# A change to a kernel

A Trainium2 kernel in raw Bass. Each change is traced through the code before it is run; then its result is given, and at the end why.

## The inputs

From the reference program:

~~~python
kernel_name = 'mk_recurrent_d2_jaxref_r8_3e0e69'
~~~

The reference program's inputs, by name, type and shape:

~~~text
L0_attn_x: float32 [8, 512, 128]
L0_attn_Wq: float32 [128, 128]
L0_attn_bq: float32 [128]
L0_attn_Wk: float32 [128, 128]
L0_attn_bk: float32 [128]
L0_attn_Wv: float32 [128, 128]
L0_attn_bv: float32 [128]
L0_attn_Wo: float32 [128, 128]
L0_attn_bo: float32 [128]
L0_ffn_ln_w: float32 [128]
L0_ffn_ln_b: float32 [128]
L0_ffn_router_w: float32 [128, 8]
L0_ffn_gate_w: float32 [8, 128, 256]
L0_ffn_up_w: float32 [8, 128, 256]
L0_ffn_down_w: float32 [8, 256, 128]
L0_ffn_sh_gate: float32 [128, 256]
L0_ffn_sh_up: float32 [128, 256]
L0_ffn_sh_down: float32 [256, 128]
L1_attn_W_in: float32 [128, 256]
L1_attn_conv_w: float32 [256, 1, 4]
L1_attn_conv_b: float32 [256]
L1_attn_W_x: float32 [256, 40]
L1_attn_W_dt: float32 [8, 256]
L1_attn_b_dt: float32 [256]
L1_attn_A_log: float32 [256, 16]
L1_attn_D: float32 [256]
L1_attn_W_out: float32 [256, 128]
L1_ffn_w_gate: int32 [384, 128]
L1_ffn_w_up: int32 [384, 128]
L1_ffn_w_down: int32 [128, 384]
~~~

## The kernel

This version passes the check below. Parts that the changes do not touch are left out, as marked.

~~~python
import concourse.bass as bass
from concourse import mybir
from contextlib import ExitStack
def attention_moe_mamba_ffn(nc, t, out):
    fp32 = mybir.dt.float32
    i32 = mybir.dt.int32
    u32 = mybir.dt.uint32
    ALU = mybir.AluOpType
    ACT = mybir.ActivationFunctionType
    X = mybir.AxisListType.X
    ds = bass.ds
    P = 128
    NB, L, D = t["x"].shape
    TPB = L // P
    NT = NB * TPB
    NE = t["router"].shape[1]
    I = t["gate"].shape[2]
    KI = I // P
    SLOT_TILES = NT + NE
    LN_EPS = 1e-5
    DI = t["W_in"].shape[1]
# ... lines 22 to 31 left out
    with ctx:
        def sb(name, shape, dt=fp32):
            return ctx.enter_context(nc.sbuf_tensor(name, shape, dt))
        def sem(name):
            return ctx.enter_context(nc.semaphore(name))
        xs_dram = nc.dram_tensor("xs_dram", [SLOT_TILES * P, D], fp32, kind="Internal").ap()
        ys_dram = nc.dram_tensor("ys_dram", [SLOT_TILES * P, D], fp32, kind="Internal").ap()
        bt_dram = nc.dram_tensor("bt_dram", [NB, NS, L], fp32, kind="Internal").ap()
        x_all = sb("x_all", [P, NT, D])
        res_all = sb("res_all", [P, NT, D])
        xnT_all = sb("xnT_all", [P, NB * L])
        nfT_all = sb("nfT_all", [P, NB * L])
        nf_all = sb("nf_all", [P, NT, D])
        vo_all = sb("vo_all", [P, NT, D])
        attn_all = sb("attn_all", [P, NT, D])
        const = sb("const", [P, t["const"].shape[1]])
        psum = ctx.enter_context(nc.psum_tensor("psum", [P, 8, 512], fp32))
        stats = sb("stats", [P, NT, 6])
# ... lines 50 to 54 left out
        W_dt = sb("W_dt", [P, DI])
        b_dt = sb("b_dt", [P, KH])
        A = sb("A", [P, KH, NS])
# ... lines 58 to 65 left out
        def sb(name, shape, dt=fp32):
            return layer0.enter_context(nc.sbuf_tensor(name, shape, dt))
# ... lines 68 to 73 left out
        Wv = sb("Wv", [P, D])
        WoT = sb("WoT", [P, D])
        Wvo = sb("Wvo", [P, D])
        vobias = sb("vobias", [P, D])
        cols = sb("cols", [P, 5])
        rows = sb("rows", [P, 3, D])
        router = sb("router", [P, NE])
        ident = const[:, 0:P]
        lower = const[:, P:2 * P]
        ones = const[:, 2 * P:3 * P]
        thr = const[:, 3 * P:3 * P + NT]
        slot_tile = const[:, 3 * P + NT:3 * P + NT + SLOT_TILES]
        eidx = const[:, 3 * P + NT + SLOT_TILES:3 * P + NT + SLOT_TILES + NE]
        bank = [psum[:, i, :] for i in range(8)]
        s_passed = sem("waits_passed")
        def alone(eng):
            eng.sem_inc(s_passed, 1)
        s_w = sem("weights_loaded")
        s_we = sem("attention_and_expert_weights_loaded")
        s_lw = sem("layer1_weights_loaded")
        s_x = [sem(f"x_loaded_{i}") for i in range(NB)]
        mean_r = sb("mean_r", [P, NT])
        rstd1 = sb("rstd1", [P, NT])
# ... lines 97 to 103 stand in the diff
            link(nc.vector.tensor_tensor(mean, me, mo, ALU.add))
            link(nc.vector.tensor_scalar(mean, mean, 0.5, None, ALU.mult))
            link(nc.vector.tensor_tensor(tmp, me, mo, ALU.subtract))
            link(nc.vector.tensor_tensor(tmp, tmp, tmp, ALU.mult))
            link(nc.vector.tensor_tensor(var, st[:, :, 2], st[:, :, 5], ALU.add))
            link(nc.vector.tensor_scalar(var, var, 1.0 / D, None, ALU.mult))
            link(nc.vector.scalar_tensor_tensor(var, tmp, 0.25, var, ALU.mult, ALU.add))
# ... lines 111 to 140 stand in the diff
                for b in range(NB):
                    sp.dma_start(x_all[:, b * TPB:(b + 1) * TPB, :],
                                 t["x"][b].rearrange("(j p) d -> p j d", p=P)).then_inc(s_x[b], 16)
                sp.wait_ge(s_w, 16 * 12)
                for dst, src in [(WqT[:, :], t["WqT"]), (WkT[:, :], t["WkT"]),
                                 (shgu[:, 0:I], t["sh_gate"]), (shgu[:, I:2 * I], t["sh_up"]),
                                 (shdown[:, :, :], t["sh_down"].rearrange("(k p) h -> p k h", p=P)),
                                 (gu[:, :, 0:I], t["gate"].rearrange("e h i -> h e i")),
                                 (gu[:, :, I:2 * I], t["up"].rearrange("e h i -> h e i")),
                                 (down[:, :, :, :], t["down"].rearrange("e (k p) h -> p e k h", p=P))]:
                    sp.dma_start(dst, src).then_inc(s_we, 16)
                sp.wait_ge(s_zero, 1)
                z4 = xs_dram.rearrange("(a p r) d -> a p (r d)", a=4, p=P)
# ... lines 154 to 159 stand in the diff
                         (router[:, :], t["router"])]
                loads += [(cols[:, i:i + 1], t[n].rearrange("(p a) -> p a", a=1))
                          for i, n in enumerate(("bq", "bk", "ln_w", "ln_b", "bv"))]
                loads += [(rows[:, i, :], t[n].rearrange("(a d) -> a d", a=1).to_broadcast([P, D]))
# ... lines 164 to 227 stand in the diff
                def link(ins):
# ... lines 229 to 348 stand in the diff
                link(nc.vector.tensor_tensor_scan(cum[:, :, :].rearrange("p e j -> p (e j)"),
                                                  cnt[:, :, :].rearrange("p e j -> p (e j)"),
                                                  cnt[:, :, :].rearrange("p e j -> p (e j)"),
                                                  0.0, ALU.add, ALU.bypass))
                link(nc.vector.tensor_tensor(slot[:, :, :], tot[:, :, None].to_broadcast([P, NE, NT]),
                                             thr[:, None, :].to_broadcast([P, NE, NT]), ALU.is_gt))
                link(nc.vector.tensor_reduce(ntile[:, :], slot[:, :, :], X, ALU.add))
                link(nc.vector.tensor_tensor_scan(tend[:, :], ntile[:, :], ntile[:, :], 0.0, ALU.add, ALU.bypass))
                link(nc.vector.tensor_tensor(base[:, :], tend[:, :], ntile[:, :], ALU.subtract))
                link(nc.vector.tensor_scalar(base[:, :], base[:, :], float(P), None, ALU.mult))
                link(nc.vector.tensor_tensor(base[:, :], base[:, :], cum[:, :, NT - 1], ALU.subtract))
# ... lines 360 to 373 left out
        with ExitStack() as ph:
            def sb3(name, shape, dt=fp32):
                return ph.enter_context(nc.sbuf_tensor(name, shape, dt))
            q_w = sb3("q_w", [P, L])
            k_w = sb3("k_w", [P, L])
            T2 = sb3("T2", [P, 2, L])
            T1 = sb3("T1", [P, 2, L])
            U = sb3("U", [P, L])
            W = sb3("W", [P, 2, L])
            PR = sb3("PR", [P, 2, L])
            PT = sb3("PT", [P, 2, TPB, P])
            wmax = sb3("wmax", [P, TPB])
            nbias = sb3("nbias", [P, TPB])
            rsum = sb3("rsum", [P, TPB])
            rinv = sb3("rinv", [P, TPB])
# ... lines 389 to 403 stand in the diff
            block = ph.enter_context(nc.Block())
            @block.gpsimd
# ... lines 406 to 426 stand in the diff
                    pe.wait_ge(S["shh"], at(b, "shh", 0))
                    nc.tensor.matmul(bank[5], WqT[:, :], xnT_all[:, ds(b * L, L)], start=True, stop=True)\
                        .then_inc(S["q_ps"], 1)
                    nc.tensor.matmul(bank[6], WkT[:, :], xnT_all[:, ds(b * L, L)], start=True, stop=True)\
                        .then_inc(S["k_ps"], 1)
                def scores(b, j):
                    if j == 0:
                        pe.wait_ge(S["q_sb"], at(b, "q_sb", 1))
                        pe.wait_ge(S["k_sb"], at(b, "k_sb", 1))
                    pe.wait_ge(S["u"], at(b, "u", j + 1 - 2))
                    nc.tensor.matmul(bank[j % 2], q_w[:, j * P:(j + 1) * P], k_w[:, :], start=True, stop=True)\
                        .then_inc(S["s_ps"], 1)
                def round_(b, more):
# ... lines 440 to 454 left out
                    def values(j):
                        w("pT_sb", j + 1)
                        if j == 0:
                            w("attn", 0)
                        for c in range(TPB):
                            ins = nc.tensor.matmul(bank[4][:, j * P:(j + 1) * P], PT[:, j % 2, c, :],
                                                   vo_all[:, ds(b * TPB + c, 1), :],
                                                   start=(c == 0), stop=(c == TPB - 1))
                        ins.then_inc(S["o_ps"], 1)
# ... lines 464 to 497 left out
            def _(act):
                def keys(b):
                    act.wait_ge(S["k_ps"], at(b, "k_ps", 1))
                    act.wait_ge(S["s_ps"], at(b, "s_ps", 0))
                    nc.scalar.activation(k_w[:, :], bank[6], ACT.Identity, bias=cols[:, 1:2]).then_inc(S["k_sb"], 1)
                def round_(b, more):
                    def w(n, c):
                        act.wait_ge(S[n], at(b, n, c))
                    def tanhs(j):
                        w("s_ps", j + 1)
                        w("u", j + 1 - 2)
                        nc.scalar.activation(T2[:, j % 2, :], bank[j % 2], ACT.Tanh, scale=0.5).then_inc(S["t2"], 1)
                        w("w", j + 1 - 2)
                        nc.scalar.activation(T1[:, j % 2, :], bank[j % 2], ACT.Tanh).then_inc(S["t1"], 1)
                    def probs(j):
# ... lines 513 to 516 left out
                        nc.scalar.activation(PR[:, j % 2, :], W[:, j % 2, :], ACT.Exp, bias=nbias[:, j:j + 1],
                                             scale=0.1, accum_out=rsum[:, j:j + 1]).then_inc(S["p"], 1)
                    def turned(j):
                        w("pT_ps", j + 1)
                        w("o_ps", j + 1 - 2)
                        nc.scalar.activation(PT[:, j % 2, :, :], bank[2 + j % 2].rearrange("p (c s) -> p c s", s=P),
                                             ACT.Copy).then_inc(S["pT_sb"], 1)
                    def shared(k):
                        w("shg_ps", k + 1)
                        w("sha", k)
                        nc.scalar.activation(sht[:, :], bank[5], ACT.Tanh, scale=0.5).then_inc(S["sht"], 1)
# ... lines 528 to 548 left out
            def _(dve):
                def attended(b):
                    dve.wait_ge(S["rinv"], at(b, "rinv", 1))
                    dve.wait_ge(S["o_ps"], at(b, "o_ps", TPB))
                    nc.vector.tensor_tensor(attn_all[:, ds(b * TPB, TPB), :],
                                            bank[4].rearrange("p (j d) -> p j d", d=D),
                                            rinv[:, :, None].to_broadcast([P, TPB, D]), ALU.mult).then_inc(S["attn"], 1)
                def queries(b):
                    dve.wait_ge(S["q_ps"], at(b, "q_ps", 1))
                    dve.wait_ge(S["s_ps"], at(b, "s_ps", 0))
                    nc.vector.tensor_scalar(q_w[:, :], bank[5], cols[:, 0:1], None, ALU.add).then_inc(S["q_sb"], 1)
                def round_(b, first, more):
                    def w(n, c):
                        dve.wait_ge(S[n], at(b, n, c))
                    def theta(j):
# ... lines 564 to 571 left out
                        nc.vector.scalar_tensor_tensor(W[:, j % 2, :], T1[:, j % 2, :], 1.5, U[:, :],
                                                       ALU.mult, ALU.add).then_inc(S["w"], 1)
                        w("w", j + 1)
                        w("nb", j + 1 - TPB)
                        nc.vector.tensor_reduce(wmax[:, j:j + 1], W[:, j % 2, :], X, ALU.max).then_inc(S["mx"], 1)
# ... lines 577 to 600 left out
                    nc.vector.tensor_tensor(res_all[:, ds(b * TPB, TPB), :], res_all[:, ds(b * TPB, TPB), :],
                                            bank[7].rearrange("p (j d) -> p j d", d=D), ALU.add).then_inc(S["res"], 1)
                    w("p", TPB)
                    w("attn", 0)
                    nc.vector.reciprocal(rinv[:, :], rsum[:, :]).then_inc(S["rinv"], 1)
# ... lines 606 to 611 left out
        with ExitStack() as ph:
            def sb4(name, shape, dt=fp32):
                return ph.enter_context(nc.sbuf_tensor(name, shape, dt))
# ... lines 615 to 624 left out
            S = {n: sem("p4_" + n) for n in names}
            s_in = [sem(f"p4_slots_loaded_{i}") for i in range(UN)]
            s_out = [sem(f"p4_slots_stored_{i}") for i in range(UN)]
            gu_flat = gu[:, :, :].rearrange("p e i -> p (e i)")
            down_flat = down[:, :, :, :].rearrange("p e k d -> p (e k d)")
            def at(r, n, c):
                return (r + 1) * names[n] + c
            def slots(dram, r, u):
                return dram[ds((r * UN + u) * P, P), :]
            block = ph.enter_context(nc.Block())
            @block.sync
            def _(sp):
                for u in range(UN):
                    sp.dma_start(xs_t[:, u, :], slots(xs_dram, 0, u)).then_inc(s_in[u], 16)
# ... lines 639 to 653 left out
                with sp.Fori(0, ROUNDS - 1) as r:
                    for u in range(UN):
                        sp.wait_ge(S["xT_ps"], at(r, "xT_ps", u + 1))
                        sp.dma_start(xs_t[:, u, :], slots(xs_dram, r + 1, u)).then_inc(s_in[u], 16)
# ... lines 658 to 665 left out
            def _(pool):
                for n, per in names.items():
                    pool.sem_inc(S[n], per)
                for u in range(UN):
                    pool.sem_inc(s_out[u], 16)
            @block.tensor
            def _(pe):
                def turn_x(r, u):
                    pe.wait_ge(s_in[u % UN], 16 * (r + u // UN + 1))
                    pe.wait_ge(S["xT"], at(r, "xT", u + 1 - 2))
                    nc.tensor.transpose(bank[u % 2][:, 0:P], xs_t[:, u % UN, :], ident).then_inc(S["xT_ps"], 1)
# ... lines 677 to 730 left out
            def _(act):
                def x_out(r, u):
                    act.wait_ge(S["xT_ps"], at(r, "xT_ps", u + 1))
                    act.wait_ge(S["gu_ps"], at(r, "gu_ps", u + 1 - 2))
                    nc.scalar.activation(xT[:, u % 2, :], bank[u % 2][:, 0:P], ACT.Copy).then_inc(S["xT"], 1)
                def tanh(r, u):
                    act.wait_ge(S["gu_ps"], at(r, "gu_ps", u + 1))
                    act.wait_ge(S["ha"], at(r, "ha", u + 1 - 2))
                    nc.scalar.activation(th[:, u % 2, :], bank[2 + u % 2][:, 0:I], ACT.Tanh, scale=0.5)\
                        .then_inc(S["th"], 1)
                x_out(0, 0)
                x_out(0, 1)
                with act.Fori(0, ROUNDS - 1) as r:
                    for u in range(UN):
                        tanh(r, u)
                        x_out(r, u + 2)
                for u in range(UN):
                    tanh(ROUNDS - 1, u)
                    if u + 2 < UN:
                        x_out(ROUNDS - 1, u + 2)
            @block.vector
            def _(dve):
                def hidden(r, u):
                    dve.wait_ge(S["th"], at(r, "th", u + 1))
                    dve.wait_ge(S["hm"], at(r, "hm", u))
                    nc.vector.scalar_tensor_tensor(ha[:, :], th[:, u % 2, :], 1.0, bank[2 + u % 2][:, 0:I],
                                                   ALU.add, ALU.mult).then_inc(S["ha"], 1)
# ... lines 758 to 781 left out
        with ExitStack() as ph:
            def sb5(name, shape, dt=fp32):
                return ph.enter_context(nc.sbuf_tensor(name, shape, dt))
            NQ = 2 * TPB
            moe_w = sb5("moe_w", [P, 2, TPB, D])
            pos_w = sb5("pos_w5", [P, 2, TPB], u32)
# ... lines 788 to 799 left out
            s_diag = sem("p5_tap_diagonals")
            s_taps = sem("p5_taps_ps")
            s_pw = [sem(f"p5_pos_ready_{i}") for i in range(2)]
            s_moe = [sem(f"p5_gathered_{i}") for i in range(2)]
            s_amin = sem("p5_A_bounded")
            s_aexp = sem("p5_A_exp")
            names = {n: 2 for n in ("gp", "gt", "gg", "sg", "x1", "xn", "xT_ps", "xT")}
            names |= {"bn": 1, "mv": 7, "var": 1, "std": 1, "rs": 1}
            S = {n: sem("p5_" + n) for n in names}
            def at(r, n, c):
                return (r + 1) * names[n] + c
            block = ph.enter_context(nc.Block())
            @block.gpsimd
            def _(pool):
                for n, per in names.items():
                    pool.sem_inc(S[n], per)
                with pool.Fori(0, NB // 2) as r:
                    for i in range(2):
                        pool.wait_ge(S["gp"], at(r, "gp", i + 1 - 2))
                        nc.gpsimd.tensor_copy(pos_w[:, i, :], pos[:, ds((r * 2 + i) * TPB, TPB)]).then_inc(s_pw[i], 1)
                        pool.wait_ge(s_pw[i], r + 1)
                        alone(pool)
                        for j in range(TPB):
                            pool.indirect_dma_start(
                                moe_w[:, i, j, :], None, ys_dram,
                                bass.IndirectOffsetOnAxis(ap=pos_w[:, i, j:j + 1], axis=0)).then_inc(s_moe[i], 16)
            @block.tensor
            def _(pe):
                pe.wait_ge(s_diag, 1)
                for h in range(KH):
                    for k in range(TAPS):
                        ins = nc.tensor.matmul(bank[2 + h][:, k * P:(k + 1) * P], ones, tapdiag[:, h, k, :],
                                               start=True, stop=True)
                ins.then_inc(s_taps, 1)
                with pe.Fori(0, NB // 2) as r:
                    for i in range(2):
                        pe.wait_ge(S["xn"], at(r, "xn", i + 1))
                        pe.wait_ge(S["xT"], at(r, "xT", i + 1 - 2))
                        for j in range(TPB):
                            ins = nc.tensor.transpose(bank[i][:, j * P:(j + 1) * P], xn1[:, i, j, :], ident)
                        ins.then_inc(S["xT_ps"], 1)
            @block.scalar
            def _(act):
                act.wait_ge(s_amin, 1)
                nc.scalar.activation(A[:, :, :], A[:, :, :], ACT.Exp).then_inc(s_aexp, 1)
                def turned(r, i):
                    act.wait_ge(S["xT_ps"], at(r, "xT_ps", i + 1))
                    nc.scalar.activation(xn1T_all[:, ds((r * 2 + i) * L, L)], bank[i], ACT.Copy).then_inc(S["xT"], 1)
                def round_(r, first):
                    for i in range(2):
                        act.wait_ge(S["gp"], at(r, "gp", i + 1))
                        act.wait_ge(S["gg"], at(r, "gg", i + 1 - 2))
                        nc.scalar.activation(gt[:, i, :], gp[:, i, :], ACT.Tanh, scale=0.5).then_inc(S["gt"], 1)
# ... lines 853 to 855 left out
                    act.wait_ge(S["var"], at(r, "var", 1))
                    act.wait_ge(S["rs"], at(r, "rs", 0))
                    nc.scalar.activation(std1[:, :], var1[:, :], ACT.Sqrt).then_inc(S["std"], 1)
# ... lines 859 to 864 left out
            def _(dve):
# ... lines 866 to 889 left out
                def norm(r):
                    dve.wait_ge(S["std"], at(r, "std", 1))
                    nc.vector.reciprocal(rs1[:, :], std1[:, :]).then_inc(S["rs"], 1)
                    dve.wait_ge(S["rs"], at(r, "rs", 1))
                    for i in range(2):
                        dve.wait_ge(S["xT_ps"], at(r, "xT_ps", i + 1 - 2))
# ... lines 896 to 899 left out
                        ins.then_inc(S["xn"], 1)
# ... lines 901 to 922 left out
                    def link(ins):
                        n[0] += 1
                        ins.then_inc(S["mv"], 1)
                        dve.wait_ge(S["mv"], at(r, "mv", n[0]))
                    mean_var(dve, link, mean1[:, :], var1[:, :], tmp1[:, :], st_w)
                    nc.vector.tensor_scalar(var1[:, :], var1[:, :], LN_EPS, None, ALU.add).then_inc(S["var"], 1)
# ... lines 929 to 946 left out
        with ExitStack() as ph:
            def sb6(name, shape, dt=fp32):
                return ph.enter_context(nc.sbuf_tensor(name, shape, dt))
            NP = NS // 2
# ... lines 951 to 955 left out
            def B_pair(q):
                half = Bbc if q < NP // 2 else Bbc2
# ... lines 958 to 989 left out
            def at(b, n, c):
                return (b + 2) * names[n] + c
# ... lines 992 to 1002 left out
            block = ph.enter_context(nc.Block())
            @block.sync
            def _(sp):
# ... lines 1006 to 1027 left out
            def _(pool):
# ... lines 1029 to 1093 left out
            def _(pe):
# ... lines 1095 to 1178 left out
            def _(act):
                act.wait_ge(s_set, 1)
                def decays(b, p, q):
                    if q == 0:
                        act.wait_ge(S["delta"], at(b, "delta", 1))
                    for h in range(KH):
                        i = 2 * q + h
                        act.wait_ge(S["scan"], at(b, "scan", i + 1 - RA))
                        for k in range(2):
                            ins = nc.scalar.activation(dA[:, i % RA, k, 1:L], delta[:, p, h, 1:L], ACT.Exp,
                                                       scale=A[:, h, 2 * q + k:2 * q + k + 1])
# ... lines 1190 to 1270 left out
            def _(dve):
# ... lines 1272 to 1372 left out
~~~

## The check

Each version is built for the chip and then run in the instruction-level simulator with its race detector on. The run must end, and the outputs must be finite and agree with the reference within bounds. A version can fail by a data race, a semaphore race, a deadlock, NaN or inf, wrong values, a read of memory that it has not written, or a refusal by the build. The simulator fills memory that was never written with NaN and refuses most reads of bytes that still belong to an earlier tile.

## Change 1, to the kernel above

~~~diff
--- before.py
+++ after.py
@@ -97,7 +97,6 @@
         rstd12 = sb("rstd12", [P, NT])
         score = sb("score", [P, NT])
         pos = sb("pos", [P, NT], u32)
-        logits = sb("logits", [P, NT, NE])
         guoff = sb("guoff", [P, SLOT_TILES], i32)
         def mean_var(dve, link, mean, var, tmp, st):
             me, mo = st[:, :, 1], st[:, :, 4]
@@ -111,30 +110,52 @@
         with ExitStack() as ph:
             def sb1(name, shape, dt=fp32):
                 return ph.enter_context(nc.sbuf_tensor(name, shape, dt))
-            var = sb1("var", [P, NT])
+            sumsq = sb1("sumsq", [P, NT])
             tmp = sb1("tmp", [P, NT])
-            std = sb1("std", [P, NT])
-            xn_w = sb1("xn_w", [P, TPB, D])
-            z_w = sb1("z_w", [P, TPB, D])
-            zw_w = sb1("zw_w", [P, TPB, D])
-            xnT_w = sb1("xnT_w", [P, L])
-            nfT_w = sb1("nfT_w", [P, L])
+            dif = sb1("dif", [P, NT])
+            std = sb1("std", [P, 2, NT])
+            eps = sb1("eps", [P, 1])
+            z_w = sb1("z_w", [P, 2, TPB, D])
             zeros = sb1("zeros", [P, SLOT_TILES * D // 4])
             bvb = sb1("bvb", [P, P])
-            names = {"xn_done": 1, "z_done": 1, "xT_ps": 1, "zT_ps": 1, "xnT_w_done": 1, "nfT_w_done": 1,
-                     "vo_ps": 1, "logit_ps": 1, "vo_done": 1, "logit_done": 1, "xnT_copied": 1,
-                     "xn_copied": 1, "nfT_copied": 1, "zw": 1, "nf": 1}
-            S = {n: sem("p1_" + n) for n in names}
+            top = sb1("top", [P, NT])
+            half = sb1("half", [P, NT])
+            eq = sb1("eq", [P, NT, NE])
+            first = sb1("first", [P, NT])
+            onehot = sb1("onehot", [P, NE, NT])
+            cnt = sb1("cnt", [P, NE, NT])
+            cum = sb1("cum", [P, NE, NT])
+            big = sb1("big", [P, SLOT_TILES, NE])
+            tot = sb1("tot", [P, NE])
+            ntile = sb1("ntile", [P, NE])
+            tend = sb1("tend", [P, NE])
+            base = sb1("base", [P, NE])
+            slot = sb1("slot", [P, NE, NT])
+            posf = sb1("posf", [P, NT])
+            exf = sb1("exf", [P, SLOT_TILES])
+            S = {n: sem("p1_" + n) for n in
+                 ("xn", "z", "xT_ps", "zT_ps", "xnT", "nfT", "vo_ps", "vo", "logit_ps", "top", "half", "score",
+                  "nf_ps", "xs")}
             s_dve = sem("p1_dve_step")
-            s_var = sem("p1_var_ready")
+            s_var = sem("p1_variance_ready")
             s_std = sem("p1_std_ready")
+            s_eps = sem("p1_eps_set")
+            s_rs = sem("p1_rstd_ready")
             s_zero = sem("p1_zeros_ready")
             s_zd = sem("p1_slots_zeroed")
+            s_ones = sem("p1_bv_ones")
             s_bvb = sem("p1_bv_broadcast")
             s_wvo = sem("p1_wvo_ps")
             s_wvo_sb = sem("p1_wvo_sb")
-            def at(b, n, c=1):
-                return (b + 1) * names[n] + c
+            s_vob = sem("p1_vo_bias_ready")
+            s_oh = sem("p2_onehot_ready")
+            s_cnt = sem("p2_counts_ps")
+            bX, bZ, bV, bN, bL = (0, 1), (2, 3), 4, (5, 7), 6
+            def tiles(b):
+                return range(b * TPB, (b + 1) * TPB)
+            def cols4(i):
+                return slice((i % TPB) * P, (i % TPB + 1) * P)
+            logit = bank[bL][:, 0:NT * NE].rearrange("p (j e) -> p j e", e=NE)
             block = ph.enter_context(nc.Block())
             @block.sync
             def _(sp):
@@ -154,6 +175,66 @@
                 for a in range(4):
                     sp.dma_start(z4[a], zeros[:, :]).then_inc(s_zd, 16)
                 sp.wait_ge(s_zd, 64)
+            @block.gpsimd
+            def _(pool):
+                nc.gpsimd.memset(eps[:, :], LN_EPS).then_inc(s_eps, 1)
+                nc.gpsimd.memset(bvb[:, :], 1.0).then_inc(s_ones, 1)
+                nc.gpsimd.memset(zeros[:, :], 0.0).then_inc(s_zero, 1)
+                nc.gpsimd.memset(W_dt[:, :], 0.0)
+                pool.wait_ge(s_ones, 1)
+                pool.wait_ge(s_w, 16 * 12)
+                nc.gpsimd.tensor_scalar(bvb[:, :], bvb[:, :], cols[:, 4:5], None, ALU.mult).then_inc(s_bvb, 1)
+            @block.tensor
+            def _(pe):
+                def turn_x(b):
+                    pe.wait_ge(S["xn"], b + 1)
+                    pe.wait_ge(S["xnT"], b + 1 - 2) if b >= 2 else None
+                    for i in tiles(b):
+                        ins = nc.tensor.transpose(bank[bX[b % 2]][:, cols4(i)], res_all[:, i, :], ident)
+                    ins.then_inc(S["xT_ps"], 1)
+                def turn_z(b):
+                    pe.wait_ge(S["z"], b + 1)
+                    pe.wait_ge(S["nfT"], b + 1 - 2) if b >= 2 else None
+                    for i in tiles(b):
+                        ins = nc.tensor.transpose(bank[bZ[b % 2]][:, cols4(i)], z_w[:, b % 2, i % TPB, :], ident)
+                    ins.then_inc(S["zT_ps"], 1)
+                def values(b):
+                    pe.wait_ge(S["xnT"], b + 1)
+                    pe.wait_ge(S["vo"], b) if b else None
+                    for i in tiles(b):
+                        ins = nc.tensor.matmul(bank[bV][:, cols4(i)], xnT_all[:, i * P:(i + 1) * P], Wvo[:, :],
+                                               start=True, stop=True)
+                    ins.then_inc(S["vo_ps"], 1)
+                def route(b):
+                    pe.wait_ge(S["nfT"], b + 1)
+                    for i in tiles(b):
+                        ins = nc.tensor.matmul(logit[:, i, :], nfT_all[:, i * P:(i + 1) * P], router[:, :],
+                                               start=True, stop=True)
+                    ins.then_inc(S["logit_ps"], 1)
+                def turn_back(b):
+                    pe.wait_ge(S["xs"], b + 1 - 2) if b >= 2 else None
+                    for i in tiles(b):
+                        ins = nc.tensor.transpose(bank[bN[b % 2]][:, cols4(i)], nfT_all[:, i * P:(i + 1) * P], ident)
+                    ins.then_inc(S["nf_ps"], 1)
+                pe.wait_ge(s_w, 16 * 12)
+                nc.tensor.matmul(bank[bN[1]][:, 0:D], Wv[:, :], WoT[:, :], start=True, stop=True)
+                pe.wait_ge(s_bvb, 1)
+                nc.tensor.matmul(bank[bN[1]][:, D:2 * D], bvb[:, :], WoT[:, :], start=True, stop=True).then_inc(s_wvo, 1)
+                for b in range(NB + 1):
+                    if b < NB:
+                        turn_x(b)
+                        turn_z(b)
+                    if b == 0:
+                        pe.wait_ge(s_wvo_sb, 1)
+                        pe.wait_ge(s_vob, 1)
+                        continue
+                    values(b - 1)
+                    route(b - 1)
+                    turn_back(b - 1)
+                pe.wait_ge(s_oh, 1)
+                oh = onehot[:, :, :].rearrange("p e j -> p (e j)")
+                nc.tensor.matmul(bank[0][:, 0:NE * NT], ones, oh, start=True, stop=True)
+                nc.tensor.matmul(bank[1][:, 0:NE * NT], lower, oh, start=True, stop=True).then_inc(s_cnt, 1)
             @block.scalar
             def _(act):
                 loads = [(const[:, :], t["const"]), (Wv[:, :], t["Wv"]), (WoT[:, :], t["WoT"]),
@@ -164,64 +245,43 @@
                           for i, n in enumerate(("bo", "ln_w", "ln_b"))]
                 for dst, src in loads:
                     act.dma_start(dst, src).then_inc(s_w, 16)
+                def turned_x(b):
+                    act.wait_ge(S["xT_ps"], b + 1)
+                    nc.scalar.activation(xnT_all[:, b * L:(b + 1) * L], bank[bX[b % 2]], ACT.Copy).then_inc(S["xnT"], 1)
+                def turned_z(b):
+                    act.wait_ge(S["zT_ps"], b + 1)
+                    nc.scalar.activation(nfT_all[:, b * L:(b + 1) * L], bank[bZ[b % 2]], ACT.Identity,
+                                         bias=cols[:, 3:4], scale=cols[:, 2:3]).then_inc(S["nfT"], 1)
+                def half_scores(b):
+                    act.wait_ge(S["top"], b + 1)
+                    nc.scalar.activation(half[:, b * TPB:(b + 1) * TPB], top[:, b * TPB:(b + 1) * TPB], ACT.Tanh,
+                                         scale=0.5).then_inc(S["half"], 1)
+                def scaled(b):
+                    act.wait_ge(S["score"], b + 1)
+                    act.wait_ge(S["nf_ps"], b + 1)
+                    for i in tiles(b):
+                        ins = nc.scalar.activation(nf_all[:, i, :], bank[bN[b % 2]][:, cols4(i)], ACT.Copy,
+                                                   scale=score[:, i:i + 1])
+                    ins.then_inc(S["xs"], 1)
+                act.wait_ge(s_eps, 1)
                 act.wait_ge(s_var, 1)
-                nc.scalar.activation(std[:, :], var[:, :], ACT.Sqrt).then_inc(s_std, 1)
+                nc.scalar.activation(std[:, 0, :], sumsq[:, :], ACT.Sqrt, bias=eps[:, 0:1], scale=1.0 / D)\
+                    .then_inc(s_std, 1)
+                act.wait_ge(s_wvo, 1)
+                nc.scalar.activation(Wvo[:, :], bank[bN[1]][:, 0:D], ACT.Copy).then_inc(s_wvo_sb, 1)
                 act.wait_ge(s_var, 2)
-                nc.scalar.activation(tmp[:, :], var[:, :], ACT.Sqrt).then_inc(s_std, 1)
-                act.wait_ge(s_w, 16 * 12)
-                with act.Fori(0, NB) as b:
-                    act.wait_ge(S["xT_ps"], at(b, "xT_ps"))
-                    act.wait_ge(S["vo_ps"], at(b, "vo_ps", 0))
-                    act.wait_ge(S["xnT_copied"], at(b, "xnT_copied", 0))
-                    nc.scalar.activation(xnT_w[:, :], bank[0], ACT.Copy).then_inc(S["xnT_w_done"], 1)
-                    act.wait_ge(S["zT_ps"], at(b, "zT_ps"))
-                    act.wait_ge(S["logit_ps"], at(b, "logit_ps", 0))
-                    act.wait_ge(S["nfT_copied"], at(b, "nfT_copied", 0))
-                    nc.scalar.activation(nfT_w[:, :], bank[1], ACT.Identity, bias=cols[:, 3:4],
-                                         scale=cols[:, 2:3]).then_inc(S["nfT_w_done"], 1)
-                    act.wait_ge(S["nfT_w_done"], at(b, "nfT_w_done"))
-                    nc.scalar.activation(nfT_all[:, ds(b * L, L)], nfT_w[:, :], ACT.Copy).then_inc(S["nfT_copied"], 1)
-            @block.gpsimd
-            def _(pool):
-                nc.gpsimd.memset(zeros[:, :], 0.0).then_inc(s_zero, 1)
-                nc.gpsimd.memset(W_dt[:, :], 0.0)
-                for n, per in names.items():
-                    pool.sem_inc(S[n], per)
-                with pool.Fori(0, NB) as b:
-                    pool.wait_ge(S["xn_done"], at(b, "xn_done"))
-                    nc.gpsimd.tensor_copy(res_all[:, ds(b * TPB, TPB), :], xn_w[:, :, :]).then_inc(S["xn_copied"], 1)
-                    pool.wait_ge(S["xnT_w_done"], at(b, "xnT_w_done"))
-                    nc.gpsimd.tensor_copy(xnT_all[:, ds(b * L, L)], xnT_w[:, :]).then_inc(S["xnT_copied"], 1)
-            @block.tensor
-            def _(pe):
-                pe.wait_ge(s_w, 16 * 12)
-                nc.tensor.matmul(bank[4][:, 0:D], Wv[:, :], WoT[:, :], start=True, stop=True)
-                pe.wait_ge(s_bvb, 1)
-                nc.tensor.matmul(bank[4][:, D:2 * D], bvb[:, :], WoT[:, :], start=True, stop=True).then_inc(s_wvo, 1)
-                pe.wait_ge(s_wvo_sb, 1)
-                with pe.Fori(0, NB) as b:
-                    pe.wait_ge(S["xn_done"], at(b, "xn_done"))
-                    pe.wait_ge(S["xnT_w_done"], at(b, "xnT_w_done", 0))
-                    for j in range(TPB):
-                        ins = nc.tensor.transpose(bank[0][:, j * P:(j + 1) * P], xn_w[:, j, :], ident)
-                    ins.then_inc(S["xT_ps"], 1)
-                    pe.wait_ge(S["z_done"], at(b, "z_done"))
-                    pe.wait_ge(S["nfT_w_done"], at(b, "nfT_w_done", 0))
-                    for j in range(TPB):
-                        ins = nc.tensor.transpose(bank[1][:, j * P:(j + 1) * P], z_w[:, j, :], ident)
-                    ins.then_inc(S["zT_ps"], 1)
-                    pe.wait_ge(S["xnT_w_done"], at(b, "xnT_w_done"))
-                    pe.wait_ge(S["vo_done"], at(b, "vo_done", 0))
-                    for j in range(TPB):
-                        ins = nc.tensor.matmul(bank[2][:, j * P:(j + 1) * P], xnT_w[:, j * P:(j + 1) * P], Wvo[:, :],
-                                               start=True, stop=True)
-                    ins.then_inc(S["vo_ps"], 1)
-                    pe.wait_ge(S["nfT_w_done"], at(b, "nfT_w_done"))
-                    pe.wait_ge(S["logit_done"], at(b, "logit_done", 0))
-                    for j in range(TPB):
-                        ins = nc.tensor.matmul(bank[3][:, j * NE:(j + 1) * NE], nfT_w[:, j * P:(j + 1) * P],
-                                               router[:, :], start=True, stop=True)
-                    ins.then_inc(S["logit_ps"], 1)
+                nc.scalar.activation(std[:, 1, :], tmp[:, :], ACT.Sqrt, bias=eps[:, 0:1], scale=1.0 / D)\
+                    .then_inc(s_std, 1)
+                for b in range(NB):
+                    turned_x(b)
+                    turned_z(b)
+                    if b >= 1:
+                        half_scores(b - 1)
+                    if b >= 2:
+                        scaled(b - 2)
+                half_scores(NB - 1)
+                scaled(NB - 2)
+                scaled(NB - 1)
             @block.vector
             def _(dve):
                 n = [0]
@@ -229,120 +289,77 @@
                     n[0] += 1
                     ins.then_inc(s_dve, 1)
                     dve.wait_ge(s_dve, n[0])
+                def norms(b):
+                    dve.wait_ge(s_rs, 1)
+                    for i in tiles(b):
+                        ins = nc.vector.tensor_scalar(res_all[:, i, :], x_all[:, i, :], mean_r[:, i:i + 1],
+                                                      rstd1[:, i:i + 1], ALU.subtract, ALU.mult)
+                    ins.then_inc(S["xn"], 1)
+                def norms2(b):
+                    dve.wait_ge(s_rs, 2)
+                    dve.wait_ge(S["zT_ps"], b + 1 - 2) if b >= 2 else None
+                    for i in tiles(b):
+                        ins = nc.vector.tensor_scalar(z_w[:, b % 2, i % TPB, :], x_all[:, i, :], mean_r[:, i:i + 1],
+                                                      rstd12[:, i:i + 1], ALU.subtract, ALU.mult)
+                    ins.then_inc(S["z"], 1)
+                def values(b):
+                    dve.wait_ge(S["vo_ps"], b + 1)
+                    nc.vector.tensor_tensor(vo_all[:, b * TPB:(b + 1) * TPB, :],
+                                            bank[bV].rearrange("p (j d) -> p j d", d=D),
+                                            vobias[:, None, :].to_broadcast([P, TPB, D]), ALU.add).then_inc(S["vo"], 1)
+                def tops(b):
+                    dve.wait_ge(S["logit_ps"], b + 1)
+                    nc.vector.tensor_reduce(top[:, b * TPB:(b + 1) * TPB], logit[:, b * TPB:(b + 1) * TPB, :], X, ALU.max)\
+                        .then_inc(S["top"], 1)
+                def scores(b):
+                    dve.wait_ge(S["half"], b + 1)
+                    nc.vector.tensor_scalar(score[:, b * TPB:(b + 1) * TPB], half[:, b * TPB:(b + 1) * TPB], 0.5, 0.5,
+                                            ALU.mult, ALU.add).then_inc(S["score"], 1)
                 for b in range(NB):
                     dve.wait_ge(s_x[b], 16)
-                    for j in range(TPB):
-                        ins = nc.vector.bn_stats(stats[:, b * TPB + j, :], x_all[:, b * TPB + j, :])
+                    for i in tiles(b):
+                        ins = nc.vector.bn_stats(stats[:, i, :], x_all[:, i, :])
                 link(ins)
-                mean_var(dve, link, mean_r[:, :], var[:, :], tmp[:, :], stats)
-                nc.vector.tensor_copy(rstd12[:, :], var[:, :])
-                link(nc.vector.tensor_scalar(std[:, :], var[:, :], 1.0, None, ALU.mult))
-                link(nc.vector.tensor_scalar(var[:, :], var[:, :], LN_EPS, None, ALU.add))
-                nc.vector.tensor_copy(rstd1[:, :], var[:, :]).then_inc(s_var, 1)
+                me, mo = stats[:, :, 1], stats[:, :, 4]
+                nc.vector.tensor_tensor(dif[:, :], me, mo, ALU.subtract)
+                nc.vector.tensor_tensor(mean_r[:, :], me, mo, ALU.add)
+                link(nc.vector.tensor_tensor(sumsq[:, :], stats[:, :, 2], stats[:, :, 5], ALU.add))
+                nc.vector.tensor_scalar(mean_r[:, :], mean_r[:, :], 0.5, None, ALU.mult)
+                link(nc.vector.tensor_tensor(dif[:, :], dif[:, :], dif[:, :], ALU.mult))
+                nc.vector.scalar_tensor_tensor(sumsq[:, :], dif[:, :], 0.25 * D, sumsq[:, :], ALU.mult, ALU.add)\
+                    .then_inc(s_var, 1)
                 dve.wait_ge(s_std, 1)
-                link(nc.vector.reciprocal(rstd1[:, :], std[:, :]))
-                link(nc.vector.tensor_tensor(var[:, :], rstd1[:, :], rstd1[:, :], ALU.mult))
-                link(nc.vector.tensor_tensor(var[:, :], var[:, :], rstd12[:, :], ALU.mult))
-                nc.vector.tensor_scalar(var[:, :], var[:, :], LN_EPS, None, ALU.add).then_inc(s_var, 1)
+                nc.vector.reciprocal(rstd1[:, :], std[:, 0, :]).then_inc(s_rs, 1)
+                norms(0)
+                link(nc.vector.tensor_tensor(tmp[:, :], rstd1[:, :], rstd1[:, :], ALU.mult))
+                dve.wait_ge(s_var, 1)
+                nc.vector.tensor_tensor(tmp[:, :], tmp[:, :], sumsq[:, :], ALU.mult).then_inc(s_var, 1)
+                dve.wait_ge(s_wvo, 1)
+                nc.vector.tensor_tensor(vobias[:, :], bank[bN[1]][:, D:2 * D], rows[:, 0, :], ALU.add).then_inc(s_vob, 1)
                 dve.wait_ge(s_std, 2)
-                link(nc.vector.reciprocal(tmp[:, :], tmp[:, :]))
-                link(nc.vector.tensor_tensor(rstd12[:, :], tmp[:, :], rstd1[:, :], ALU.mult))
-                dve.wait_ge(s_w, 16 * 12)
-                link(nc.vector.memset(bvb[:, :], 1.0))
-                nc.vector.tensor_scalar(bvb[:, :], bvb[:, :], cols[:, 4:5], None, ALU.mult).then_inc(s_bvb, 1)
-                dve.wait_ge(s_wvo, 1)
-                nc.vector.tensor_copy(Wvo[:, :], bank[4][:, 0:D])
-                link(nc.vector.tensor_tensor(vobias[:, :], bank[4][:, D:2 * D], rows[:, 0, :], ALU.add))
-                dve.sem_inc(s_wvo_sb, 1)
-                def norms(b):
-                    dve.wait_ge(S["xT_ps"], at(b, "xT_ps", 0))
-                    dve.wait_ge(S["xn_copied"], at(b, "xn_copied", 0))
-                    for j in range(TPB):
-                        ins = nc.vector.tensor_scalar(xn_w[:, j, :], x_all[:, ds(b * TPB + j, 1), :],
-                                                      mean_r[:, ds(b * TPB + j, 1)], rstd1[:, ds(b * TPB + j, 1)],
-                                                      ALU.subtract, ALU.mult)
-                    ins.then_inc(S["xn_done"], 1)
-                    dve.wait_ge(S["zT_ps"], at(b, "zT_ps", 0))
-                    dve.wait_ge(S["zw"], at(b, "zw", 0))
-                    for j in range(TPB):
-                        ins = nc.vector.tensor_scalar(z_w[:, j, :], x_all[:, ds(b * TPB + j, 1), :],
-                                                      mean_r[:, ds(b * TPB + j, 1)], rstd12[:, ds(b * TPB + j, 1)],
-                                                      ALU.subtract, ALU.mult)
-                    ins.then_inc(S["z_done"], 1)
-                    dve.wait_ge(S["z_done"], at(b, "z_done"))
-                    dve.wait_ge(S["nf"], at(b, "nf", 0))
-                    nc.vector.tensor_tensor(zw_w[:, :, :], z_w[:, :, :], rows[:, 1:2, :].to_broadcast([P, TPB, D]),
-                                            ALU.mult).then_inc(S["zw"], 1)
-                    dve.wait_ge(S["zw"], at(b, "zw"))
-                    nc.vector.tensor_tensor(nf_all[:, ds(b * TPB, TPB), :], zw_w[:, :, :],
-                                            rows[:, 2:3, :].to_broadcast([P, TPB, D]), ALU.add).then_inc(S["nf"], 1)
-                def values_logits(b):
-                    dve.wait_ge(S["vo_ps"], at(b, "vo_ps"))
-                    nc.vector.tensor_tensor(vo_all[:, ds(b * TPB, TPB), :],
-                                            bank[2].rearrange("p (j d) -> p j d", d=D),
-                                            vobias[:, None, :].to_broadcast([P, TPB, D]), ALU.add)\
-                        .then_inc(S["vo_done"], 1)
-                    dve.wait_ge(S["logit_ps"], at(b, "logit_ps"))
-                    nc.vector.tensor_copy(logits[:, ds(b * TPB, TPB), :],
-                                          bank[3][:, 0:TPB * NE].rearrange("p (j e) -> p j e", e=NE))\
-                        .then_inc(S["logit_done"], 1)
-                norms(0)
-                with dve.Fori(1, NB) as b:
+                link(nc.vector.reciprocal(rstd12[:, :], std[:, 1, :]))
+                nc.vector.tensor_tensor(rstd12[:, :], rstd12[:, :], rstd1[:, :], ALU.mult).then_inc(s_rs, 1)
+                norms2(0)
+                dve.wait_ge(s_vob, 1)
+                for b in range(1, NB):
                     norms(b)
-                    values_logits(b - 1)
-                values_logits(NB - 1)
-        with ExitStack() as ph:
-            def sb2(name, shape, dt=fp32):
-                return ph.enter_context(nc.sbuf_tensor(name, shape, dt))
-            top = sb2("top", [P, NT])
-            eq = sb2("eq", [P, NT, NE])
-            first = sb2("first", [P, NT])
-            onehot = sb2("onehot", [P, NE, NT])
-            cnt = sb2("cnt", [P, NE, NT])
-            cum = sb2("cum", [P, NE, NT])
-            big = sb2("big", [P, SLOT_TILES, NE])
-            tot = sb2("tot", [P, NE])
-            ntile = sb2("ntile", [P, NE])
-            tend = sb2("tend", [P, NE])
-            base = sb2("base", [P, NE])
-            slot = sb2("slot", [P, NE, NT])
-            posf = sb2("posf", [P, NT])
-            exf = sb2("exf", [P, SLOT_TILES])
-            s_oh = sem("p2_onehot_ready")
-            s_cnt = sem("p2_counts_ps")
-            s_top = sem("p2_top_ready")
-            s_tanh = sem("p2_tanh_ready")
-            s_dve2 = sem("p2_dve_step")
-            block = ph.enter_context(nc.Block())
-            @block.tensor
-            def _(pe):
-                pe.wait_ge(s_oh, 1)
-                oh = onehot[:, :, :].rearrange("p e j -> p (e j)")
-                nc.tensor.matmul(bank[0][:, 0:NE * NT], ones, oh, start=True, stop=True)
-                nc.tensor.matmul(bank[1][:, 0:NE * NT], lower, oh, start=True, stop=True).then_inc(s_cnt, 1)
-            @block.scalar
-            def _(act):
-                act.wait_ge(s_top, 1)
-                nc.scalar.activation(score[:, :], top[:, :], ACT.Tanh, scale=0.5).then_inc(s_tanh, 1)
-            @block.vector
-            def _(dve):
-                n = [0]
-                def link(ins):
-                    n[0] += 1
-                    ins.then_inc(s_dve2, 1)
-                    dve.wait_ge(s_dve2, n[0])
-                link(nc.vector.tensor_reduce(top[:, :], logits[:, :, :], X, ALU.max))
-                link(nc.vector.tensor_tensor(eq[:, :, :], logits[:, :, :],
-                                             top[:, :, None].to_broadcast([P, NT, NE]), ALU.is_equal))
-                dve.sem_inc(s_top, 1)
+                    norms2(b)
+                    values(b - 1)
+                    tops(b - 1)
+                    if b >= 2:
+                        scores(b - 2)
+                values(NB - 1)
+                tops(NB - 1)
+                scores(NB - 2)
+                dve.wait_ge(S["top"], NB)
+                link(nc.vector.tensor_tensor(eq[:, :, :], logit, top[:, :, None].to_broadcast([P, NT, NE]), ALU.is_equal))
+                scores(NB - 1)
                 link(nc.vector.tensor_tensor(eq[:, :, :], eq[:, :, :],
                                              eidx[:, None, :].to_broadcast([P, NT, NE]), ALU.mult))
                 link(nc.vector.tensor_reduce(first[:, :], eq[:, :, :], X, ALU.min))
                 link(nc.vector.tensor_tensor(onehot[:, :, :], first[:, None, :].to_broadcast([P, NE, NT]),
                                              eidx[:, :, None].to_broadcast([P, NE, NT]), ALU.is_equal))
                 dve.sem_inc(s_oh, 1)
-                dve.wait_ge(s_tanh, 1)
-                nc.vector.tensor_scalar(score[:, :], score[:, :], 0.5, 0.5, ALU.mult, ALU.add)
                 dve.wait_ge(s_cnt, 1)
                 link(nc.vector.tensor_copy(cnt[:, :, :], bank[0][:, 0:NE * NT].rearrange("p (e j) -> p e j", e=NE)))
                 link(nc.vector.tensor_reduce(tot[:, :], cnt[:, :, :], X, ALU.add))
@@ -389,15 +406,11 @@
             sht = sb3("sht", [P, L])
             sha = sb3("sha", [P, L])
             shh = sb3("shh", [P, KI, L])
-            xs_w = sb3("xs_w", [P, 2, TPB, D])
-            pos_w = sb3("pos_w", [P, 2, TPB], u32)
             names = {"q_ps": 1, "k_ps": 1, "q_sb": 1, "k_sb": 1, "s_ps": TPB, "t2": TPB, "t1": TPB, "u": TPB,
                      "w": TPB, "mx": TPB, "nb": TPB, "p": TPB, "pT_ps": TPB, "pT_sb": TPB, "o_ps": TPB,
                      "rinv": 1, "attn": 1, "shg_ps": KI, "sht": KI, "sha": KI, "shh": KI, "shd_ps": 1, "res": 1}
             S = {n: sem("p3_" + n) for n in names}
-            s_xs = [sem(f"p3_xs_ready_{i}") for i in range(2)]
-            s_pw = [sem(f"p3_pos_ready_{i}") for i in range(2)]
-            s_sc = [sem(f"p3_scattered_{i}") for i in range(2)]
+            s_sc = sem("p3_scattered")
             s_cr = sem("p3_credits_given")
             def at(b, n, c):
                 return (b + 1) * names[n] + c
@@ -406,21 +419,10 @@
             def _(pool):
                 for n, per in names.items():
                     pool.sem_inc(S[n], per)
-                with pool.Fori(0, NB // 2) as b2:
-                    for i in range(2):
-                        nc.gpsimd.tensor_copy(pos_w[:, i, :], pos[:, ds((b2 * 2 + i) * TPB, TPB)]).then_inc(s_pw[i], 1)
-                        nc.gpsimd.tensor_tensor(xs_w[:, i, :, :], nf_all[:, ds((b2 * 2 + i) * TPB, TPB), :],
-                                                score[:, ds((b2 * 2 + i) * TPB, TPB), None]
-                                                .to_broadcast([P, TPB, D]), ALU.mult).then_inc(s_xs[i], 1)
-                        pool.wait_ge(s_pw[i], b2 + 1)
-                        pool.wait_ge(s_xs[i], b2 + 1)
-                        alone(pool)
-                        for j in range(TPB):
-                            pool.indirect_dma_start(
-                                xs_dram, bass.IndirectOffsetOnAxis(ap=pos_w[:, i, j:j + 1], axis=0),
-                                xs_w[:, i, j, :], None).then_inc(s_sc[i], 16)
-                    for i in range(2):
-                        pool.wait_ge(s_sc[i], (b2 + 1) * 16 * TPB)
+                for i in range(NT):
+                    pool.indirect_dma_start(xs_dram, bass.IndirectOffsetOnAxis(ap=pos[:, i:i + 1], axis=0),
+                                            nf_all[:, i, :], None).then_inc(s_sc, 16)
+                pool.wait_ge(s_sc, NT * 16)
             @block.tensor
             def _(pe):
                 def queries_keys(b):
~~~

### Trace

1. Hunks in order.
 - `logits` is dropped.
 - Phase 1 buffers and semaphores are replaced. The phase 2 buffers move in. Banks: `bX=(0,1)`, `bZ=(2,3)`, `bV=4`, `bN=(5,7)`, `bL=6`.
 - Pool sets `eps`, `bvb`, `zeros` and `W_dt`, and scales `bvb`.
 - PE is unrolled with `turn_x`, `turn_z`, `values`, `route`, `turn_back`, then the counts.
 - ACT does `turned_x`, `turned_z`, `half_scores`, `scaled`, two Sqrt and the `Wvo` copy.
 - DVE does the statistics, `norms`, `norms2`, `values`, `tops`, `scores`. The second block is merged in.
 - Phase 3 Pool scatters `nf_all` directly, indexed by `pos[:, i:i+1]`, on one semaphore `s_sc`.

2. Statistics. `sumsq` = s2 + s5 + 0.25·D·dif², which is D times the old variance. ACT takes sqrt(sumsq/D + eps), the old expression. `tmp` = rstd1²·sumsq, so the second Sqrt gives sqrt(rstd1²·var + eps), again the old value. RAW pairs: the `sumsq` and `dif` writes are closed by `link`, `rstd1` by `s_rs` ≥ 1 inside `norms(0)`, `tmp` by `link`, and `rstd12` by `link` then `s_rs` ≥ 2. `mean_r` is halved before the linked `dif` square. `eps` is written by Pool and closed by `act.wait_ge(s_eps, 1)`.

3. Routing data. `nf_all` was z·ln_w + ln_b, later multiplied by `score`. Now `nfT_all` holds scale `cols[:, 2:3]` and bias `cols[:, 3:4]`; `turn_back` transposes it back, and `scaled` multiplies by `score[:, i:i+1]`, one scalar per token partition. The product equals the old `xs_w`. ACT, not Pool, reads PSUM, which is legal. Pool's `tensor_scalar` touches SBUF only.

4. Weights. Twelve loads (4 + 5 + 3) match `16 * 12`. Pool waits for `s_w` before reading `cols`. DVE reads `rows[:, 0, :]` without its own `s_w` wait, but it waits on `s_wvo`, which PE raises only after `pe.wait_ge(s_w, 16 * 12)`. `Wvo` is written by ACT, and PE waits `s_wvo_sb` at b = 0 before its first use.

5. Deadlock? PE at b = 0 needs `xn` ≥ 1 and `z` ≥ 1. DVE reaches `norms2(0)` after `s_wvo`, which PE issued earlier. In trip 2, ACT does `turned_x(2)`, `turned_z(2)`, `half_scores(1)` (top ≥ 2), `scaled(0)` (score ≥ 1, nf_ps ≥ 1). DVE in trip 2 does `values(1)`, `tops(1)`, `scores(0)` with half ≥ 1 from ACT's trip 1. PE's `turn_back(1)` has no wait; `turn_back(2)` waits xs ≥ 1 from that `scaled(0)`. At the tail DVE waits half ≥ NB−1, then top ≥ NB, then half ≥ NB; ACT delivers them in that order. No cycle.

6. Bank reuse. `bX` and `bZ`: the `xnT` and `nfT` waits at b−1 cover the two-deep reuse. `z_w`: `zT_ps` ≥ b−1. Bank 4: `pe.wait_ge(S["vo"], b)`. Banks 5 and 7: `xs` ≥ b−1; bank 7's first use is also held by `s_wvo_sb` and `s_vob`. Counts in banks 0 and 1: PE has already waited `xnT` ≥ NB.

7. Bank 6. `route(b)` writes columns of tile group b while `tops(b-1)` reads columns of group b−1 in the same bank. Is there an order? `route` waits only for `nfT` ≥ b+1. In a middle trip, say b = 2, PE has first run `turn_x(3)`, waiting xn ≥ 4. DVE raises that in `norms(3)`, queued behind `tops(1)`; the Trainium skill's PSUM page calls the VectorE queue strict FIFO. That orders the middle trips.

8. The last trip has no `turn_x`. PE runs `values(NB-1)`, waiting vo ≥ NB−1, raised by DVE's `values(NB-2)`, which is before `tops(NB-2)`. Then `route(NB-1)` waits nfT ≥ NB, raised by `turned_z(NB-1)`, which precedes ACT's `half_scores(NB-2)`. `turn_back(NB-2)` waits only xs ≥ NB−3. So no wait places `tops(NB-2)` before `route(NB-1)`. A TensorE write and a VectorE read of bank 6 are unordered, in disjoint columns. The removed `logit_done` wait used to protect this. In time PE must run a group of `values` matmuls first, so a real overlap is unlikely; by ordering it is open.

9. Bank 7 at the start. PE raises `s_wvo` once. ACT then runs `nc.scalar.activation(Wvo[:, :], bank[bN[1]][:, 0:D], ...)`, and DVE runs `nc.vector.tensor_tensor(vobias[:, :], bank[bN[1]][:, D:2 * D], ...)`. Each waits `s_wvo` ≥ 1 and nothing between them. Both cover all 128 partitions of one bank. The Trainium skill's PSUM page says two engines on one bank and quadrant collide even for read against read and with disjoint columns. The old code made both reads on DVE. Here both may start on the same increment.

10. Semaphores. Every new name has one incrementing engine, or one DMA total waited in full: `s_sc` waits `NT * 16`. No intermediate `s_sc` value is used. The scatters read `pos` and `nf_all` after the earlier block, and their targets are the zeroed slots SP waited for with `s_zd` ≥ 64. The old two-deep buffers are gone together with their waits.

11. Tail on DVE. `eq` reads `logit` whole after `tops(NB-1)`, which waited logit_ps ≥ NB, and after `S["top"]` ≥ NB. The in-place multiply follows a `link`. `onehot` is linked before `sem_inc(s_oh, 1)`. The `pos` computation is left out.

12. Space. Five 2 KiB windows go and one 4 KiB `z_w` comes; growth is small, so no sum is needed.

13. Weighing. Values, progress and writes before reads hold. Two accesses have nothing ordering them in one PSUM bank: ACT and DVE on bank 7 after `s_wvo`, met first and likely to overlap in time, and PE against DVE on bank 6 in the last trip. Both use disjoint columns, so a detector working by bytes would let them pass; one working by bank reports them. The forecast is a race on a PSUM bank, with real doubt over granularity.

Verdict before the run: it fails with a data race (chance of passing: 42 in 100).

### Result

The version failed with a data race.

~~~text
PsumBankConflict: PSUM bank conflict (core 0): DVE READ(psum) and the earlier Activation READ(psum) both use PSUM bank 7, partitions 0-31, and nothing orders them: the earlier instruction is Activation instruction #14 and engine DVE is only synchronized with Activation instructions through #13.
Prior Instruction I-330 : ACT Activation wait:S[p1_wvo_ps]>=1 out=[dt.float32@Wvo_set:[[128, 128], [1, 128]]] in=[dt.float32@psum_set+3584:[[4096, 128], [1, 128]], 0, 1, 0] func=ActivationFunctionType.Copy  update:S[p1_wvo_sb]++1
Current Instruction I-492 : DVE TensorTensor wait:S[p1_wvo_ps]>=1 out=[dt.float32@vobias_set:[[128, 128], [1, 128]]] in=[dt.float32@psum_set+3712:[[4096, 128], [1, 128]], dt.float32@rows_set:[[384, 128], [1, 128]]] op=AluOpType.add  update:S[p1_vo_bias_ready]++1
~~~

## Trying a fix

Step 9 found it: Activation #14 (I-330) and DVE I-492 both read bank 7 after p1_wvo_ps >= 1. DVE must instead wait for s_wvo_sb, which I-330 raises on completion. Step 8's open bank 6 pair needs a wait on "top" in route.

~~~diff
--- before.py
+++ after.py
@@ -208,4 +208,5 @@
                 def route(b):
                     pe.wait_ge(S["nfT"], b + 1)
+                    pe.wait_ge(S["top"], b) if b else None
                     for i in tiles(b):
                         ins = nc.tensor.matmul(logit[:, i, :], nfT_all[:, i * P:(i + 1) * P], router[:, :],
@@ -335,5 +336,5 @@
                 dve.wait_ge(s_var, 1)
                 nc.vector.tensor_tensor(tmp[:, :], tmp[:, :], sumsq[:, :], ALU.mult).then_inc(s_var, 1)
-                dve.wait_ge(s_wvo, 1)
+                dve.wait_ge(s_wvo_sb, 1)
                 nc.vector.tensor_tensor(vobias[:, :], bank[bN[1]][:, D:2 * D], rows[:, 0, :], ALU.add).then_inc(s_vob, 1)
                 dve.wait_ge(s_std, 2)
~~~

The ACT copy waits for s_wvo and raises s_wvo_sb, so the DVE read follows both the matmuls and that copy. ACT needs only the first variance before it, so no cycle forms. route(b) now follows tops(b-1), whose logits come from PE's previous trip, so that wait is also reachable. The main doubt is a later fault, in the left-out position arithmetic or the unthrottled scatters, that the first one hid. Chance of passing: 83 in 100.

The patched version passed the check.

The run confirms that both waits are reachable and the check passes; the patched version was not run on a chip. The first wait cures the reported fault by giving up the overlap of the two bank 7 reads; by the code, leaving DVE's wait as it was and making ACT wait for `s_vob` before its copy would serve too; that was not run. The wait in `route`, redundant in the middle trips, was not tested alone. "ACT needs only the first variance" omits `act.wait_ge(s_eps, 1)`.

## Why change 1 failed

The rule is that of the check and of the Trainium skill's PSUM page: two engines on one bank and the same 32-partition quadrant need an order, reads and disjoint columns included. Before the change DVE alone read both products, in bank 4.

A chip would be harmed whenever the reads overlap: the same page measured ScalarE read against VectorE read raising `PSUM_COLLISION`, mostly with wrong data. How often they would overlap here is not run.

The trace in hindsight. The forecast was right. Step 9 decided it, and it holds. Step 2 is loose in one place: the last writes of `sumsq` and `tmp` carry `.then_inc(s_var, 1)` and are closed by the `s_var` waits, not by `link`. Step 5 is wrong in one detail: ACT does not deliver `top` at the tail; DVE raises it itself in `tops(NB-1)`, so its finding of no cycle stands.

Step 13's "real doubt over granularity" is settled: the check works by bank and a range of partitions, here 0-31, and disjoint columns do not help.

Step 8's second fault, `route(NB-1)` against `tops(NB-2)` on bank 6, was not reported. The patched version closes it with `pe.wait_ge(S["top"], b)`; whether the version would have stopped there without that wait is not run.

Step 12's "growth is small" is a guess: it counts the windows but not the second block's buffers, now alive beside `zeros`. Step 11 notes that the `pos` lines are left out.

To carry over. When a change moves one of two PSUM accesses to another engine, check that the two lie in different banks or different 32-partition quadrants, or that semaphores order them; one shared producer semaphore and disjoint columns give no order.
